# A change to a kernel

A Trainium2 kernel in raw Bass. Each change is traced through the code before it is run; then its result is given, and at the end why.

## The inputs

From the reference program:

~~~python
kernel_name = 'mk_audio_tower_d1_tok_audfeat256_r4_4c1b69'
~~~

The reference program's inputs, by name, type and shape:

~~~text
x: float32 [8, 4, 375]
L0_tok_W1: float32 [64, 4]
L0_tok_b1: float32 [64]
L0_tok_W2: float32 [64, 64]
L0_tok_b2: float32 [64]
L0_tok_W3: float32 [64, 4]
L0_tok_b3: float32 [64]
L0_tok_W4: float32 [64, 64]
L0_tok_b4: float32 [64]
L0_attn_edge_index: int32 [2, 16384]
L0_attn_edge_attr: float32 [16384, 3]
L0_attn_Wq: float32 [64, 64]
L0_attn_bq: float32 [64]
L0_attn_Wk: float32 [64, 64]
L0_attn_bk: float32 [64]
L0_attn_Wv: float32 [64, 64]
L0_attn_bv: float32 [64]
L0_attn_Wo: float32 [64, 64]
L0_attn_bo: float32 [64]
L0_attn_We: float32 [3, 8]
L0_attn_be: float32 [8]
L0_ffn_W_gat: float32 [64, 16]
L0_ffn_att_src: float32 [4, 4]
L0_ffn_att_dst: float32 [4, 4]
L0_ffn_b_gat: float32 [16]
L0_ffn_ln_gamma: float32 [16]
L0_ffn_ln_beta: float32 [16]
L0_ffn_W1: float32 [4, 64, 128]
L0_ffn_b1: float32 [4, 128]
L0_ffn_W2: float32 [4, 128, 64]
L0_ffn_b2: float32 [4, 64]
L0_ffn_edge_index: int32 [2, 262144]
~~~

## The kernel

This version passes the check below. Parts that the changes do not touch are left out, as marked.

~~~python
from contextlib import ExitStack
from itertools import chain
import numpy as np
import concourse.bass as bass
from concourse import mybir
F32 = mybir.dt.float32
F16 = mybir.dt.float16
BF16 = mybir.dt.bfloat16
I32 = mybir.dt.int32
ALU = mybir.AluOpType
ACT = mybir.ActivationFunctionType
AX = mybir.AxisListType.X
MAX_ALL = bass.bass_isa.ReduceOp.max
B, DIN, L, D = 8, 4, 375, 64
STEPS = 8
H, HD = 8, 8
M = B * L
P = 125
KT = L // P
NT = M // P
GH, EX = 4, 4
GF = GH * EX
# ... lines 23 to 31 left out
CAP = 104
OWN_PARTS, OWN_KEEP = 8, 24
RANKS = 8
# ... lines 35 to 42 stand in the diff
GROUP = 64
PART, KEEP = 128, 24
# ... lines 45 to 49 left out
NPART = JG // PART
WIDE, MORE = 1024, 16
NWIDE = JG // WIDE
KEPT = NPART * KEEP + NWIDE * MORE
HOTS = KEPT // 16
LO, HI = 64, 47
HALF_IOTA = 192
FINDS = (L + 7) // 8
RES = 2 * GH + GF
# ... lines 59 to 61 left out
MAX_ROW = BIAS_ROW + 3
MAX_PARTS = 2
ONES_ROW = 3 * H
def constants():
# ... lines 66 to 75 left out
        for part in range(3):
# ... lines 77 to 83 left out
    scale = np.ones((128, 1), np.float32)
# ... lines 85 to 94 left out
def graph_transformer_block(nc, x, w_step, w_in, w_mix, w_c,
# ... lines 96 to 100 left out
    with ctx:
        def sb(name, shape, dt=F32):
            return ctx.enter_context(nc.sbuf_tensor(name, shape, dt))
        def sem(name):
# ... lines 105 to 112 stand in the diff
        wstep = sb("wstep", [128, 128])
        win = sb("win", [128, 128])
# ... lines 115 to 118 left out
        eps = sb("eps", [128, 1])
# ... lines 120 to 124 left out
        vecs = sb("vecs", [128, 5, GF])
# ... lines 126 to 135 left out
        part = sb("part", [128, 1])
# ... lines 137 to 141 left out
        def view(first, at, shape, dt=F32):
# ... lines 143 to 152 left out
        stat = sb("stat", [128, 4, NT])
# ... lines 154 to 171 left out
        on = view(5, 9 * L, [KT, D])
# ... lines 173 to 185 left out
        bias = sb("bias", [128, KT, H])
# ... lines 187 to 204 left out
        src_idx = sb("src_idx", [128, CAP], I32)
# ... lines 206 to 213 left out
        packed_i, below_i, real_src = (search_words[:, k * REALS:(k + 1) * REALS].bitcast(I32) for k in range(3))
        real_tmp, real_tile, real_own = (hot_words[:, 2 * k * REALS:2 * (k + 1) * REALS].bitcast(F32) for k in range(3))
# ... lines 216 to 228 stand in the diff
        flags = sb("flags", [128, 6])
        clamped = sb("clamped", [128, NT])
        clampT = sb("clampT", [128, 128])
        counts = sb("counts", [HI, LO])
        node_counts = sb("node_counts", [NT, P])
        got = state[:, :, :].rearrange("p a b -> p (a b)")[:, 0:CAP * (GF + GH)].rearrange(
            "p (c f) -> p c f", f=GF + GH)
# ... lines 236 to 244 left out
        gprod = sb("gprod", [128, NT, GF])
        sums = sb("sums", [128, NT])
        lastrow = sb("lastrow", [128, GF + GH])
        ends = sb("ends", [128, NT, RES])
# ... lines 249 to 251 left out
        s1, s2, s3, s4 = (sb(f"s{k}", [128, NT, GH]) for k in range(1, 5))
# ... lines 253 to 263 left out
        wts = sb("wts", [128, 3, NT, GH])
        gnum = sb("gnum", [128, NT, GF])
        gsq = sb("gsq", [128, NT, GF])
        own_row = sb("own_row", [128, 1])
        gate = sb("gate", [128, NT, EX])
        other_num = sb("other_num", [128, NT, GF])
        other_den = sb("other_den", [128, NT, GH])
        beta = sb("beta", [128, EX])
        wins = sb("wins", [128, NT, EX])
        pairs_won = sb("pairs_won", [128, 3, NT, EX])
        hid = tok_x[:, 0:EX, :]
        pairs = view(0, 0, [B // 2, L])
        yexp = view(0, 0, [NT, EX, D])
        wide = view(3, 0, [CAP * NT])
        res = view(5, 0, [CAP, RES])
# ... lines 279 to 296 left out
        hist_done = sem("hist_done")
        counts_sunk = sem("counts_sunk")
        counts_folded = sem("counts_folded")
        counts_ready = sem("counts_ready")
# ... lines 301 to 321 left out
        var_ready = sem("var_ready")
        std_ready = sem("std_ready")
# ... lines 324 to 364 left out
        y_copied = sem("y_copied")
# ... lines 366 to 374 stand in the diff
        flags_ready = sem("flags_ready")
# ... lines 376 to 387 left out
        g_res_out = sem("g_res_out")
# ... lines 389 to 397 stand in the diff
        block = ctx.enter_context(nc.Block())
        class Own:
            def __init__(self, eng, own):
                self.eng, self.own, self.n = eng, own, 0
            def did(self, ins):
                ins.then_inc(self.own, 1)
                self.n += 1
            def settle(self):
                self.eng.wait_ge(self.own, self.n)
# ... lines 407 to 409 left out
        def if_lists_overflowed(eng, body, at_end=None):
            eng.wait_ge(over_ready, 1)
            over = eng.value_load(over_i[0:1, 0:1], min_val=0, max_val=1)
            with eng.If(over > 0):
                with eng.Fori(0, E_GAT // GROUP) as i:
                    body(i)
                if at_end:
# ... lines 417 to 427 stand in the diff
        N_WEIGHTS = 10
# ... lines 429 to 439 left out
        def order(ahead, behind=1):
# ... lines 441 to 460 left out
        def bc(ap, axis, shape):
            return ap.unsqueeze(axis).to_broadcast(shape)
# ... lines 463 to 478 left out
        def _(sp):
            sp.dma_start(tgt_i[:, :], att_tgt).then_inc(tgt_in, 16)
            for k in range(2):
                sp.dma_start(search[:, k, JA:], c_iota[:, k * HALF_IOTA:(k + 1) * HALF_IOTA]).then_inc(tgt_in, 16)
            sp.dma_start(iota[:, :], c_iota).then_inc(tgt_in, 16)
            sp.dma_start(part[:, :], c_part).then_inc(tgt_in, 16)
            sp.dma_start(dst_i, gat_dst).then_inc(edges_in, 16)
            sp.dma_start(src_i, gat_src).then_inc(edges_in, 16)
            sp.wait_ge(zeros_set, 1)
            sp.dma_start(exchange.rearrange("(p s) a -> p (s a)", p=P), own_tab[0:P, :]).then_inc(exchange_zeroed, 16)
            for a, b_ in ((sel[:, :, :, :, :], c_sel), (ext[:, :, :], c_ext), (q_ones[:, :], c_q_ones),
                          (eyeb[:, :], c_eyeb), (qk_scale[:, :], c_scale)):
                sp.dma_start(a, b_).then_inc(consts_in, 16)
            for a, b_ in ((wqk[:, :], w_qk), (wv[:, :], w_v), (wo[:, :], w_o), (wgat[:, :], w_gat),
# ... lines 493 to 496 left out
                sp.dma_start(a, b_).then_inc(weights_in, 16)
            with sp.Fori(0, B // 2) as i:
                for par in range(2):
                    for g, done in enumerate((max0_in, max1_in)):
                        sp.wait_ge(maxT_ready, 4 * i + 2 * par + g + 1)
                        for r in range(2):
                            for w in range(2):
                                to, at = 64 * w + MAX_ROW, (2 * w + r) * MAX_PARTS
                                sp.dma_start(qst[to:to + MAX_PARTS, par, 2 * g + r, :], maxT[at:at + MAX_PARTS, g, :]).then_inc(done, 16)
            sp.wait_ge(tab_ready, 1)
# ... lines 507 to 529 stand in the diff
                    flat = a.rearrange("(o p) j -> o (p j)", o=1)
                    sp.dma_start(raw_i[:, k, :], flat[:, bass.ds(i * GROUP, GROUP)].to_broadcast([128, GROUP])).then_inc(g_raw_in, 16)
# ... lines 532 to 539 stand in the diff
        @block.gpsimd
        def _(pool):
# ... lines 542 to 559 left out
            pool.tensor_scalar(f_count, src_i, float(LAST), NOT_COUNTED, ALU.is_lt, ALU.mult).then_inc(counts_keyed, 1)
# ... lines 561 to 575 left out
            def gather_rows(first, end, done):
                for c in range(first, end):
                    pool.indirect_dma_start(
                        out=got[:, c, :], out_offset=None, in_=node_rows,
                        in_offset=bass.IndirectOffsetOnAxis(ap=src_idx[:, c:c + 1], axis=0)).then_inc(done, 16)
            def gather_ends(first, end, done, table=edge_rows, idx=end_idx):
                for t in range(first, end):
                    pool.indirect_dma_start(
                        out=ends[:, t, :], out_offset=None, in_=table,
                        in_offset=bass.IndirectOffsetOnAxis(ap=idx[:, t:t + 1], axis=0)).then_inc(done, 16)
            pool.wait_ge(lists_ready, 1)
            pool.wait_ge(tab_out, 16)
            gather_rows(0, NEAR - 4, gathered)
# ... lines 589 to 592 left out
                    in_offset=bass.IndirectOffsetOnAxis(ap=pack_idx[:, k:k + 1], axis=0)).then_inc(packed_in, 16)
# ... lines 594 to 605 stand in the diff
                pool.sem_clear(done)
                pool.sem_inc(tell, 1)
            def group_rows(i):
# ... lines 609 to 611 left out
                take(pool, g_res_out, 16)
# ... lines 613 to 623 stand in the diff
                rows = slice(32 * (b // 2), 32 * (b // 2) + n)
# ... lines 625 to 630 left out
            def quarter(b, r, way):
                at = 64 * (way ^ turned(b, r - 1))
# ... lines 633 to 663 left out
            def mix_up(b, stop):
                at = 64 * turned(b, STEPS - 1)
                return pe.matmul(mixed(b), wmix[at:at + 64, :], state[at:at + 64, b, 0:L], start=False, stop=stop)
            def mix_down(b, stop):
                at = 64 - 64 * turned(b, STEPS - 1)
# ... lines 669 to 700 left out
            def pass_through(kind, par, half, i, b, made):
# ... lines 702 to 733 left out
                elif kind in ("pv0", "pv1"):
                    first = H // 2 if kind == "pv0" else 0
# ... lines 736 to 892 left out
        def _(act):
# ... lines 894 to 932 left out
            def passed(kind, par, half, i, b):
# ... lines 934 to 945 left out
                elif kind in ("q0", "q1", "q2", "q3"):
                    act.wait_ge(misc_full, 2 * half + (i + 1))
                    act.activation(qst[:, par, int(kind[1]), :], ps[:, bank, 0:L], ACT.Identity,
                                   bias=q_ones[:, 0:1]).then_inc(free, 1)
# ... lines 950 to 983 left out
            def row_stats(b, piece):
                for k in range(KT):
# ... lines 986 to 990 left out
                    else:
                        act.activation(scrap, row, ACT.Square, bias=stat[0:P, 0, t], accum_out=sums[0:P, t]).then_inc(stats_ready, 1)
# ... lines 993 to 1012 left out
            act.sem_inc(exp_done, 2)
# ... lines 1014 to 1022 left out
            def exponentials(n, out_, in_):
                act.wait_ge(exp_in, n)
                act.activation(out_, in_, ACT.Exp).then_inc(exp_out, 1)
# ... lines 1026 to 1033 left out
            def group_exponentials(i):
# ... lines 1035 to 1037 left out
                act.activation(wts[0:P, 0:2, :, :], wts[0:P, 0:2, :, :], ACT.Exp).then_inc(g_exp_out, 1)
            def other_weights():
                act.activation(wts[0:P, 1:3, :, :], wts[0:P, 1:3, :, :], ACT.Exp).then_inc(g_exp_out, 1)
            def other_weights_again():
                take(act, g_exp_in, 1)
# ... lines 1043 to 1055 stand in the diff
            did, settle = own.did, own.settle
            did(v.memset(state[:, :, 0:1], 0.0))
            v.memset(state[:, :, L + 1:L + 2], 0.0).then_inc(state_zeroed, 1)
            did(v.memset(eps[:, :], EPS))
            did(v.memset(flags[:, :], 0.0))
# ... lines 1061 to 1067 stand in the diff
                did(v.tensor_copy(search[:, k, 0:JA], tgt_i[:, :]))
            did(v.tensor_scalar(own_row[:, :], part[:, :], float(JA) / RANKS, float(JA), ALU.mult, ALU.add))
            did(v.tensor_scalar(lane_no[:, :], part[:, :], 1.0 / RANKS, None, ALU.mult))
            for k in range(PACKS):
                did(v.tensor_scalar(place_no[:, k:k + 1], part[:, :], 1.0 / RANKS, 128.0 * k - NOWHERE, ALU.mult, ALU.add))
# ... lines 1073 to 1101 left out
            def real_edges():
# ... lines 1103 to 1114 left out
                v.sem_inc(keys_done, 1)
# ... lines 1116 to 1187 left out
            def count_steps():
# ... lines 1189 to 1204 left out
                for r in range(MORE // 8):
                    at = NPART * KEEP + 8 * NWIDE * r
# ... lines 1207 to 1230 left out
            list_work = chain(lane_steps(), count_steps())
# ... lines 1232 to 1314 left out
            def owner_steps():
                v.wait_ge(table_in, 16)
                for r in range(OWN_KEEP // 8):
                    yield from eighths_round(r)
                lowest = own_some.rearrange("p (q k) -> p q k", q=OWN_PARTS)[:, :, OWN_KEEP - 1]
                did(v.tensor_reduce(flags[0:P, 1:2], lowest, AX, ALU.max))
                settle()
                for c in range(0, CAP, 8):
                    owner_round(c)
                    yield
                did(v.tensor_copy(flags[0:P, 2:3], own_list[0:P, CAP - 1:CAP]))
                settle()
                did(v.tensor_reduce(flags[:, 3:4], flags[:, 0:3], AX, ALU.max))
                settle()
                for k in (4, 5):
                    did(v.tensor_tensor(flags[:, 3:4], flags[:, 3:4], flags[:, k:k + 1], ALU.max))
                    settle()
                yield
# ... lines 1333 to 1347 stand in the diff
                v.sem_inc(ends_known, 1)
            def lanes_of_places():
                v.wait_ge(starts_done, 1)
                start, end = over_cols[0:P, 1:2], over_cols[0:P, 2:3]
                did(v.tensor_copy(start, ps[0:P, 4, 0:1]))
                did(v.tensor_tensor(end, ps[0:P, 4, 0:1], over_cols[0:P, 0:1], ALU.add))
                did(v.tensor_scalar(picks[0:P, EXTRA + 1:EXTRA + 2], ps[0:P, 4, 0:1], -NOWHERE, None, ALU.add))
# ... lines 1355 to 1364 left out
                v.sem_inc(flags_ready, 1)
# ... lines 1366 to 1385 left out
            def spread_in():
                v.wait_ge(spread_done, 1)
                half = EXTRA // 2
                for j in range(2):
                    did(v.tensor_copy(got[0:P, SPLIT + j * half:SPLIT + (j + 1) * half, :],
# ... lines 1391 to 1397 stand in the diff
                v.wait_ge(cut, 2 * b + 1)
                v.tensor_copy(parts[:, 1, :], rest[:, :]).then_inc(cut, 1)
                v.wait_ge(cut, 2 * b + 2)
                v.tensor_tensor(parts[:, 2, :], rest[:, :], parts[:, 1, :], ALU.subtract).then_inc(parts_ready, 1)
            def cut_maxima(g, b):
                v.wait_ge(max_done, b * (KT * H) + KT * (4 * g + 4))
                high, low = (nparts[0:P, g, :, :, :, c] for c in range(MAX_PARTS))
                top = negmax[0:P, :, 4 * g:4 * g + 4].rearrange("p k (r w) -> p k w r", w=2)
                v.tensor_copy(high, top).then_inc(ncut, 1)
                v.wait_ge(ncut, 2 * b + g + 1)
                v.tensor_tensor(low, top, high, ALU.subtract).then_inc(negmax_ready, 1)
            def passed(kind, par, half, i, b):
# ... lines 1410 to 1412 left out
                elif kind in ("norm0", "norm1"):
# ... lines 1414 to 1416 left out
                    v.reciprocal(rden[0:P, :, :], turned[:, :, :, HD]).then_inc(rden_ready, 1)
# ... lines 1418 to 1421 left out
                elif kind == "out":
# ... lines 1423 to 1427 left out
                    v.sem_inc(free, 1)
            def maxima(n, head, bank):
                for t in range(KT):
                    v.wait_ge(score_full, n * KT + (t + 1))
                    v.tensor_reduce(negmax[0:P, t:t + 1, head], ps[0:P, bank + t, 0:L], AX, ALU.max, negate=True).then_inc(max_done, 1)
# ... lines 1433 to 1450 left out
            def variances(first, end):
                t = slice(first * KT, end * KT)
                v.wait_ge(stats_ready, 2 * KT * end)
                v.tensor_scalar(stat[0:P, 2, t], sums[0:P, t], 1.0 / D, EPS, ALU.mult, ALU.add).then_inc(var_ready, 1)
            def normalise_again(first, end, n):
                v.wait_ge(std_ready, n)
                did(v.reciprocal(stat[0:P, 1, first * KT:end * KT], stat[0:P, 3, first * KT:end * KT]))
                settle()
                for t in range(first * KT, end * KT):
                    ins = v.tensor_scalar(xn[0:P, t, :], h[0:P, t, :], stat[0:P, 0, t:t + 1], stat[0:P, 1, t:t + 1],
                                          ALU.add, ALU.mult)
                    if t % KT == KT - 1:
                        ins.then_inc(xn_ready, 1)
            def turn(b, par, half, i, ahead, behind=1):
                for kind, k, off in order(ahead, behind):
                    if kind == "step" and ahead:
                        maxima((b + 1) * H + k, k + 1 - 2 * (k % 2), 0)
                    elif kind in ("cut0", "cut1"):
# ... lines 1469 to 1475 stand in the diff
                        passed(kind, (par + off) % 2, half, i, b + off)
                        i = i + 1
                        if not ahead and (kind, off) == ("norm1", 0):
                            normalise_again(0, SOON, 1)
# ... lines 1480 to 1486 stand in the diff
            variances(SOON, B)
# ... lines 1488 to 1490 left out
            hg = ps[0:P, 7, 0:NT * GF].rearrange("p (t f) -> p t f", t=NT)
            r16 = [P, NT, GF]
            def by_head(ap):
                return ap.rearrange("p t (h e) -> p t h e", h=GH)
# ... lines 1495 to 1499 left out
            v.sem_inc(tab_ready, 1)
            v.tensor_tensor(gprod[0:P, :, :], hg, bc(vecs[0:P, 1, :], 1, r16), ALU.mult).then_inc(gat_read, 1)
# ... lines 1502 to 1516 left out
            def hot_group(i):
                if i > 1:
                    v.wait_ge(hist_done, i - 1)
                js = slice(16 * i, 16 * i + 16)
                v.tensor_tensor(hot_lo[:, i % 2, :, :], bc(lo_h[:, js], 2, [128, 16, LO]),
                                bc(iota_ps[:, 0:LO], 1, [128, 16, LO]), ALU.is_equal)
                v.tensor_tensor(hot_hi[:, i % 2, :, :], bc(hi_h[:, js], 2, [128, 16, HI]),
                                bc(iota_ps[:, 0:HI], 1, [128, 16, HI]), ALU.is_equal).then_inc(hot_ready, 1)
            def expert_output(n):
                b, e = divmod(n, EX)
                v.wait_ge(y_full, n + EX + 1)
# ... lines 1528 to 1540 stand in the diff
            def clamped_scores():
                v.wait_ge(lastrow_in, 16)
                did(v.tensor_tensor(e_self, tab[0:P, :, GF:GF + GH], adst[0:P, :, :], ALU.add))
                settle()
                did(v.scalar_tensor_tensor(out=e_self, in0=e_self, scalar=0.2, in1=e_self, op0=ALU.mult, op1=ALU.max))
                did(v.tensor_tensor(e_clamp, adst[0:P, :, :], bc(lastrow[0:P, GF:GF + GH], 1, r4), ALU.add))
# ... lines 1547 to 1609 left out
            def ask_exp(n):
                v.sem_inc(exp_in, 1)
                v.wait_ge(exp_out, n)
            def part_sums(k, done, n, c0, c1):
                v.wait_ge(done, n)
                for step, _ in enumerate(edge_sums(c0, c1, lambda: v.wait_ge(exp_out, k))):
                    if step == 0:
                        settle()
                        v.sem_inc(exp_in, 1)
                    yield
                v.sem_inc(res_ready, 1)
# ... lines 1621 to 1627 stand in the diff
            hot_group(0)
# ... lines 1629 to 1631 left out
            v.tensor_reduce(flag_row[0:1, 0:1], ps[0:1, 5, 0:128], AX, ALU.max).then_inc(over_own, 1)
# ... lines 1633 to 1635 left out
            v.sem_inc(y_copied, 2)
            for n in range(ROUNDS):
                expert_output(n)
                if n + 1 < HOTS:
# ... lines 1640 to 1642 left out
                if n == SPREAD:
# ... lines 1644 to 1664 stand in the diff
            did(v.tensor_copy(clamped[0:P, :], ps[0:P, 7, 320:320 + NT]))
# ... lines 1666 to 1668 left out
            did(v.tensor_reduce(beta[0:P, :], vecs[0:P, 4, :].rearrange("p (h e) -> p e h", h=GH), AX, ALU.add))
# ... lines 1670 to 1676 stand in the diff
                v.sem_inc(g_exp_in, 1)
                take(v, g_exp_out, 1)
            r4 = [P, NT, GH]
            def group_sums(i):
                v.sem_clear(vec)
                own.n = 0
                v.sem_inc(g_next, 1)
# ... lines 1684 to 1723 left out
                v.sem_inc(g_lists, 1)
# ... lines 1725 to 1728 left out
                v.sem_inc(g_res, 1)
# ... lines 1730 to 1744 left out
                for part_, k in ((acc, 0), (ends, 1)):
                    did(v.tensor_tensor(part_[0:P, :, GH:2 * GH], part_[0:P, :, GH:2 * GH], wts[0:P, k, :, :], ALU.mult))
                    did(v.tensor_tensor(by_head(part_[0:P, :, 2 * GH:RES]), by_head(part_[0:P, :, 2 * GH:RES]),
                                        bc(wts[0:P, k, :, :], 3, [P, NT, GH, EX]), ALU.mult))
                settle()
                did(v.tensor_tensor(acc[0:P, :, GH:RES], acc[0:P, :, GH:RES], ends[0:P, :, GH:RES], ALU.add))
                settle()
            counted = own.n
# ... lines 1753 to 1758 stand in the diff
                did(v.memset(acc[0:P, :, 0:GH], NEG))
# ... lines 1760 to 1764 left out
                did(v.tensor_copy(ends[0:P, :, :], acc[0:P, :, :]))
                did(v.memset(has_real[0:P, :], 1.0))
                settle()
                clamped_scores()
# ... lines 1769 to 1855 stand in the diff
            L0_attn_edge_index, L0_attn_edge_attr, L0_attn_Wq, L0_attn_bq, L0_attn_Wk, L0_attn_bk, L0_attn_Wv,
# ... lines 1857 to 1908 left out
~~~

## The check

Each version is built for the chip and then run in the instruction-level simulator with its race detector on. The run must end, and the outputs must be finite and agree with the reference within bounds. A version can fail by a data race, a semaphore race, a deadlock, NaN or inf, wrong values, a read of memory that it has not written, or a refusal by the build. The simulator fills memory that was never written with NaN and refuses most reads of bytes that still belong to an earlier tile. The race detector takes semaphore waits and drains, with what follows from them, as order. Queue order serves between TensorE's matmuls and transposes, except in the row-tile case below; on another engine it does not order a compute instruction's write after an earlier compute instruction's read, whatever the distance. It also counts as data races, when nothing orders them, two engines on one PSUM bank and 32-partition quadrant, reads included; two matmuls from different row tiles of one tiling mode into one bank and quadrant; and two Pool instructions in which different Q7 cores both read or both write the same 16 partitions, the cores being counted from each operand's start partition. A wait on an engine's compute instruction covers its earlier compute instructions. Most reads of SBUF or PSUM bytes last written under another tensor's name are refused, padding included.

## Change 1, to the kernel above

~~~diff
--- before.py
+++ after.py
@@ -35,8 +35,8 @@
 SLOTS = 128 * RANKS
 SRC_BITS, TILE_BITS = 12, 5
 SKIP = float(P * SLOTS + 72000)
-NEAR, SPLIT = 52, 76
-TOP, MID = 14, 8
+NEAR, SPLIT = 60, 76
+TOP, MID = 11, 7
 EXTRA = CAP - SPLIT
 PACKS = 2
 NOWHERE = 1000.0
@@ -105,8 +105,7 @@
             return ctx.enter_context(nc.semaphore(name))
         exchange = nc.dram_tensor("exchange", (P * SLOTS, 1), F32, kind="Internal").ap()
         node_rows = nc.dram_tensor("node_rows", (M, GF + GH), F32, kind="Internal").ap()
-        near_rows = nc.dram_tensor("near_rows", (P * NEAR, RES), F32, kind="Internal").ap()
-        middle_rows = nc.dram_tensor("middle_rows", (P * SPLIT, RES), F32, kind="Internal").ap()
+        part_rows = nc.dram_tensor("part_rows", (P * CAP, RES), F32, kind="Internal").ap()
         count_rows = nc.dram_tensor("count_rows", (HI * LO, 1), F32, kind="Internal").ap()
         edge_rows = nc.dram_tensor("edge_rows", (P * CAP, RES), F32, kind="Internal").ap()
         ps = ctx.enter_context(nc.psum_tensor("ps", [128, 8, 512], F32))
@@ -216,13 +215,12 @@
         low_i, code_i = (spare[:, k * KEPT:(k + 1) * KEPT].bitcast(I32) for k in (2, 3))
         node_i = search[:, :, :].rearrange("p a b -> p (a b)")[:, 0:KEPT].bitcast(I32)
         endf = sb("endf", [128, 2, NT])
-        near_idx = sb("near_idx", [128, NT], I32)
-        middle_idx = sb("middle_idx", [128, NT], I32)
+        part_idx = sb("part_idx", [128, NT], I32)
         pack_idx = sb("pack_idx", [128, PACKS], I32)
         lane_no = sb("lane_no", [128, 1])
         place_no = sb("place_no", [128, PACKS])
         place_col = sb("place_col", [128, PACKS])
-        over_cols = sb("over_cols", [128, 3])
+        over_cols = sb("over_cols", [128, 6])
         end_idx = sb("end_idx", [128, NT], I32)
         has_real = sb("has_real", [128, NT])
         ones_of = sb("ones_of", [128, NT])
@@ -366,9 +364,8 @@
         exp_in = sem("exp_in")
         exp_out = sem("exp_out")
         res_ready = sem("res_ready")
-        near_out = sem("near_out")
-        middle_out = sem("middle_out")
-        late_out = sem("late_out")
+        rows_out = sem("rows_out")
+        ends_late = sem("ends_late")
         ends_in = sem("ends_in")
         out_ready = sem("out_ready")
         out_done = sem("out_done")
@@ -389,9 +386,6 @@
         g_ends_in = sem("g_ends_in")
         ones_set = sem("ones_set")
         xT_ones_set = sem("xT_ones_set")
-        gates_ready = sem("gates_ready")
-        act_weighed = sem("act_weighed")
-        pool_weighed = sem("pool_weighed")
         cut = sem("cut")
         ncut = sem("ncut")
         rden_ready = sem("rden_ready")
@@ -417,11 +411,11 @@
                     at_end()
         SOON = B - 2
         ROUNDS_AHEAD = 3
-        PIECES = {2: (2, 0, 0, 1, 3, 0, 1, 0), 1: (1, 0, 1, 1, 3, 1, 1, 0), 0: (3, 3, 3, 3, 3, 3, 3, 3)}
+        PIECES = {2: (2, 0, 0, 1, 2, 0, 1, 0), 1: (1, 0, 1, 1, 3, 1, 1, 0), 0: (3, 3, 3, 3, 3, 3, 3, 3)}
         ROUNDS = B * EX
-        SPREAD = 16
-        NEAR_EXP, MID_EXP, LATE_EXP = 20, 27, 29
-        FOLD = 29
+        SPREAD = 19
+        NEAR_EXP, MID_EXP, LATE_EXP = 23, 27, 29
+        FOLD = 27
         N_CONSTS = 5
         TOK_ORDER = (0, 2, 4, 6, 1, 3, 5, 7)
         C_BANK, VAR_BANK = (0, 1, 3, 4), (5, 2, 5, 2)
@@ -507,23 +501,18 @@
             sp.dma_start(node_rows.rearrange("(t p) f -> p t f", p=P), tab[0:P, :, :]).then_inc(tab_out, 16)
             sp.wait_ge(tab_out, 16)
             sp.dma_start(lastrow[:, :], node_rows[LAST:LAST + 1, :].to_broadcast([128, GF + GH])).then_inc(lastrow_in, 16)
-            def rows_of(table):
-                return table.rearrange("(p c) f -> p c f", p=P)
-            near, middle, late = slice(0, NEAR), slice(NEAR, SPLIT), slice(SPLIT, CAP)
+            def part_out(c0, c1):
+                sp.dma_start(part_rows[P * c0:P * c1, :].rearrange("(p c) f -> p c f", p=P), res[0:P, c0:c1, :]).then_inc(rows_out, 16)
             sp.wait_ge(res_ready, 1)
-            sp.dma_start(rows_of(near_rows), res[0:P, near, :]).then_inc(near_out, 16)
-            sp.wait_ge(near_out, 16)
-            sp.dma_start(rows_of(middle_rows)[:, near, :], res[0:P, near, :]).then_inc(middle_out, 16)
-            sp.dma_start(rows_of(edge_rows)[:, near, :], res[0:P, near, :]).then_inc(late_out, 16)
+            part_out(0, NEAR)
             sp.wait_ge(res_ready, 2)
-            sp.dma_start(rows_of(middle_rows)[:, middle, :], res[0:P, middle, :]).then_inc(middle_out, 16)
-            sp.dma_start(rows_of(edge_rows)[:, middle, :], res[0:P, middle, :]).then_inc(late_out, 16)
-            sp.wait_ge(res_ready, 3)
-            sp.dma_start(rows_of(edge_rows)[:, late, :], res[0:P, late, :]).then_inc(late_out, 16)
+            part_out(NEAR, SPLIT)
             sp.wait_ge(counts_ready, 1)
             sp.dma_start(count_rows.rearrange("(h l) a -> h (l a)", h=HI), counts[:, :]).then_inc(counts_out, 16)
             sp.wait_ge(counts_out, 16)
             sp.dma_start(node_counts[:, :], count_rows[0:M, :].rearrange("(t p) a -> t (p a)", p=P)).then_inc(counts_in, 16)
+            sp.wait_ge(res_ready, 3)
+            part_out(SPLIT, CAP)
             def group_in(i):
                 take(sp, g_next, 1)
                 for k, a in enumerate((gat_src, gat_dst)):
@@ -532,8 +521,7 @@
                 take(sp, g_res, 1)
                 sp.dma_start(edge_rows.rearrange("(p c) f -> p c f", p=P), res[0:P, :, :]).then_inc(g_res_out, 16)
             if_lists_overflowed(sp, group_in)
-            for half in range(2):
-                t = slice(half * NT // 2, (half + 1) * NT // 2)
+            for half, t in enumerate((slice(TOP, NT), slice(0, TOP))):
                 sp.wait_ge(out_ready, half + 1)
                 sp.dma_start(out.rearrange("b (k p) d -> p (b k) d", p=P)[:, t, :], h[0:P, t, :]).then_inc(out_done, 16)
             sp.wait_ge(out_done, 32)
@@ -594,12 +582,9 @@
             gather_rows(NEAR - 4, NEAR, gathered)
             gather_rows(NEAR, SPLIT, gathered_mid)
             pool.wait_ge(ends_known, 1)
-            pool.wait_ge(near_out, 16)
-            gather_ends(TOP, NT, ends_in, near_rows, near_idx)
-            pool.wait_ge(middle_out, 32)
-            gather_ends(MID, TOP, ends_in, middle_rows, middle_idx)
-            pool.wait_ge(late_out, 48)
-            gather_ends(0, MID, ends_in)
+            for n, (first, end, c1, done) in enumerate(((TOP, NT, NEAR, ends_in), (MID, TOP, SPLIT, ends_late), (0, MID, CAP, ends_late))):
+                pool.wait_ge(rows_out, 16 * (n + 1))
+                gather_ends(first, end, done, part_rows[0:P * c1, :], part_idx)
             def landed(done, n, tell):
                 pool.wait_ge(done, 16 * n)
                 pool.dma_reset(range(done.num, done.num + 1))
@@ -613,11 +598,6 @@
                 gather_ends(0, NT, g_ends_gathered)
                 landed(g_ends_gathered, NT, g_ends_in)
             if_lists_overflowed(pool, group_rows)
-            pool.wait_ge(gates_ready, 1)
-            for half, e in ((0, 3), (1, 3)):
-                t = slice(half * NT // 2, (half + 1) * NT // 2)
-                pool.tensor_tensor(yexp[0:P, t, e, :], yexp[0:P, t, e, :], bc(gate[0:P, t, e], 2, [P, NT // 2, D]),
-                                   ALU.mult).then_inc(pool_weighed, 1)
         @block.tensor
         def _(pe):
             def ones_and_x(b, n):
@@ -1043,13 +1023,11 @@
                 other_weights()
             exponentials(4, wts[0:P, 1:3, :, :], wts[0:P, 1:3, :, :])
             if_lists_overflowed(act, group_exponentials, other_weights_again)
-            exponentials(5, wts[0:P, 0:2, :, :], wts[0:P, 0:2, :, :])
-            act.wait_ge(var_ready, 3)
-            act.activation(stat[0:P, 3, :], stat[0:P, 0, :], ACT.Sqrt, scale=1.0 / GF, bias=eps[0:P, 0:1]).then_inc(std_ready, 1)
-            exponentials(6, gate[0:P, :, :], gate[0:P, :, :])
-            act.wait_ge(gates_ready, 1)
-            for t in range(NT):
-                act.activation(yexp[0:P, t, 2, :], yexp[0:P, t, 2, :], ACT.Copy, scale=gate[0:P, t, 2:3]).then_inc(act_weighed, 1)
+            for k, t in enumerate((slice(TOP, NT), slice(0, TOP))):
+                exponentials(5 + 2 * k, wts[0:P, 0:2, t, :], wts[0:P, 0:2, t, :])
+                act.wait_ge(var_ready, 3 + k)
+                act.activation(stat[0:P, 3, t], stat[0:P, 0, t], ACT.Sqrt, scale=1.0 / GF, bias=eps[0:P, 0:1]).then_inc(std_ready, 1)
+                exponentials(6 + 2 * k, gate[0:P, t, :], gate[0:P, t, :])
         @block.vector
         def _(v):
             own = Own(v, vec)
@@ -1061,7 +1039,7 @@
             did(v.memset(ones_of[:, :], 1.0))
             did(v.memset(biasT[:, :], 1.0))
             did(v.memset(adst_e[:, :, :], 0.0))
-            for idx in (src_idx, end_idx, near_idx, middle_idx):
+            for idx in (src_idx, end_idx, part_idx):
                 did(v.memset(idx[:, :], 0))
             v.wait_ge(tgt_in, 80)
             for k in range(2):
@@ -1333,15 +1311,26 @@
                 decode()
                 v.sem_inc(lists_ready, 1)
             def nearer_ends():
-                did(v.tensor_scalar(over_cols[0:P, 1:2], part[0:P, :], float(NEAR) / RANKS, None, ALU.mult))
-                did(v.tensor_scalar(over_cols[0:P, 2:3], part[0:P, :], float(SPLIT) / RANKS, None, ALU.mult))
+                at = s1[0:P, :, 0]
+                did(v.tensor_scalar(over_cols[0:P, 3:4], part[0:P, :], float(NEAR) / RANKS, None, ALU.mult))
+                did(v.tensor_scalar(over_cols[0:P, 4:5], part[0:P, :], float(SPLIT - 2 * NEAR) / RANKS, float((P - 1) * NEAR), ALU.mult, ALU.add))
+                did(v.tensor_scalar(over_cols[0:P, 5:6], part[0:P, :], float(EXTRA + NEAR - SPLIT) / RANKS, float((P - 1) * (SPLIT - NEAR)),
+                                    ALU.mult, ALU.add))
+                did(v.tensor_scalar(at[:, TOP:NT], endf[0:P, 1, TOP:NT], float(NEAR - 1), None, ALU.min))
+                did(v.tensor_scalar(at[:, MID:TOP], endf[0:P, 1, MID:TOP], float(SPLIT - 1), None, ALU.min))
+                did(v.tensor_copy(at[:, 0:MID], endf[0:P, 1, 0:MID]))
                 did(v.tensor_scalar(over_cols[0:P, 0:1], endf[0:P, 0, 0:1], -float(SPLIT), 0.0, ALU.add, ALU.max))
                 did(v.tensor_copy(picks[0:P, 0:EXTRA], src_idx[0:P, SPLIT:CAP]))
                 did(v.tensor_copy(picks[0:P, EXTRA:EXTRA + 1], lane_no[0:P, :]))
                 settle()
                 v.tensor_scalar(below_me[0:P, 0:P], iota[0:P, 0:P], lane_no[0:P, 0:1], None, ALU.is_gt).then_inc(extra_counted, 1)
-                did(v.tensor_scalar(near_idx[0:P, :], endf[0:P, 1, :], float(NEAR - 1), over_cols[0:P, 1:2], ALU.min, ALU.add))
-                did(v.tensor_scalar(middle_idx[0:P, :], endf[0:P, 1, :], float(SPLIT - 1), over_cols[0:P, 2:3], ALU.min, ALU.add))
+                in_middle, in_last = s1[0:P, :, 1], s1[0:P, :, 2]
+                did(v.tensor_scalar(in_middle, at, float(NEAR), over_cols[0:P, 4:5], ALU.is_ge, ALU.mult))
+                did(v.tensor_scalar(in_last, at, float(SPLIT), over_cols[0:P, 5:6], ALU.is_ge, ALU.mult))
+                settle()
+                did(v.scalar_tensor_tensor(out=at, in0=at, scalar=over_cols[0:P, 3:4], in1=in_middle, op0=ALU.add, op1=ALU.add))
+                settle()
+                did(v.tensor_tensor(part_idx[0:P, :], at, in_last, ALU.add))
                 did(v.tensor_scalar(flags[0:P, 0:1], endf[0:P, 0, TOP:TOP + 1], float(NEAR), None, ALU.is_gt))
                 did(v.tensor_scalar(flags[0:P, 1:2], endf[0:P, 0, MID:MID + 1], float(SPLIT), None, ALU.is_gt))
                 settle()
@@ -1391,7 +1380,7 @@
                                       ps[0:P, 4 + j, 192:192 + half * (GF + GH)].rearrange("p (c f) -> p c f", f=GF + GH)))
                 settle()
                 v.sem_inc(spread_read, 1)
-            list_work = chain(list_work, owner_steps())
+            own_work = chain(list_work, owner_steps())
             def make_parts(b, written):
                 v.wait_ge(*written)
                 v.tensor_tensor(rest[:, :], qk32[:, :], parts[:, 0, :], ALU.subtract).then_inc(cut, 1)
@@ -1469,7 +1458,7 @@
                         cut_maxima(int(kind[3]), b + off)
                     elif kind == "extra":
                         for _ in range(PIECES[ahead][k]):
-                            next(list_work, None)
+                            next(list_work if ahead == 2 else own_work, None)
                         if not ahead and k == H - 1:
                             variances(0, SOON)
                     elif kind not in PRIVATE:
@@ -1480,7 +1469,7 @@
             for q in range(B // 2):
                 v.wait_ge(*freed(0, row_at[q]))
             turns(v, turn, unrolled=True)
-            for _ in list_work:
+            for _ in own_work:
                 pass
             v.wait_ge(even_free, (N_SHARED + 1) // 2)
             v.wait_ge(odd_free, N_SHARED // 2)
@@ -1528,13 +1517,6 @@
                 v.tensor_tensor(yexp[0:P, b * KT:(b + 1) * KT, e, :],
                                 ps[0:P, 4 + e % 2, 0:KT * D].rearrange("p (k d) -> p k d", k=KT),
                                 bc(b2s[0:P, e, :], 1, [P, KT, D]), ALU.add).then_inc(y_copied, 1)
-            def differences(first, end):
-                v.wait_ge(y_copied, end * EX + 2)
-                t = slice(first * KT, end * KT)
-                for e in range(1, EX):
-                    did(v.tensor_tensor(yexp[0:P, t, e, :], yexp[0:P, t, e, :], yexp[0:P, t, 0, :], ALU.subtract))
-                    yield
-                did(v.tensor_tensor(h[0:P, t, :], h[0:P, t, :], yexp[0:P, t, 0, :], ALU.add))
             r4 = [P, NT, GH]
             r44 = [P, NT, GH, EX]
             e_self, e_clamp, e_real, mask = (s[0:P, :, :] for s in (s1, s2, s3, s4))
@@ -1621,7 +1603,6 @@
             near = part_sums(1, gathered, 16 * NEAR, 0, NEAR)
             middle = part_sums(2, gathered_mid, 16 * (SPLIT - NEAR), NEAR, SPLIT)
             late = part_sums(3, spread_read, 1, SPLIT, CAP)
-            most, rest_ = differences(0, 6), differences(6, B)
             targets = NT // 2
             segment_ends()
             nearer_ends()
@@ -1644,21 +1625,22 @@
                     spread_rows()
                     next(near)
                     spread_in()
-                elif SPREAD < n <= SPREAD + 3:
-                    next(near, None)
-                elif 23 <= n <= 26:
+                elif n == SPREAD + 1:
+                    for _ in near:
+                        pass
+                elif n == 23:
+                    next(middle)
+                elif 24 <= n < 27:
                     next(middle, None)
-                    if n == 26:
-                        next(late)
-                elif n > 26:
+                elif n >= 27:
                     next(late, None)
-                    if n == 27:
-                        v.wait_ge(hist_done, HOTS)
-                        v.tensor_copy(clampT[0:2 * HI, :], ps[0:2 * HI, 7, 0:2 * LO]).then_inc(counts_sunk, 1)
-                    if n == FOLD + 1:
-                        v.wait_ge(counts_folded, 1)
-                        v.tensor_copy(counts[:, :], ps[0:HI, 7, 256:256 + LO]).then_inc(counts_ready, 1)
-            for work in (near, middle, late, most, rest_):
+                if n == HOTS:
+                    v.wait_ge(hist_done, HOTS)
+                    v.tensor_copy(clampT[0:2 * HI, :], ps[0:2 * HI, 7, 0:2 * LO]).then_inc(counts_sunk, 1)
+                elif n == FOLD + 1:
+                    v.wait_ge(counts_folded, 1)
+                    v.tensor_copy(counts[:, :], ps[0:HI, 7, 256:256 + LO]).then_inc(counts_ready, 1)
+            for work in (middle, late):
                 for _ in work:
                     pass
             v.wait_ge(counts_turned, 1)
@@ -1670,7 +1652,7 @@
             did(v.tensor_copy(wins[0:P, :, :], bc(iota[0:P, 0:EX], 1, [P, NT, EX])))
             settle()
             did(v.tensor_scalar(beta[0:P, :], beta[0:P, :], 1.0 / GH, None, ALU.mult))
-            v.wait_ge(ends_in, 16 * NT)
+            v.wait_ge(ends_in, 16 * (NT - TOP))
             settle()
             def ask_group_exp():
                 settle()
@@ -1753,6 +1735,7 @@
             v.wait_ge(over_ready, 1)
             over = v.value_load(over_i[0:1, 0:1], min_val=0, max_val=1)
             with v.If(over > 0):
+                v.wait_ge(ends_late, 16 * TOP)
                 did(v.memset(acc[0:P, :, :], 0.0))
                 did(v.memset(clamped[0:P, :], 0.0))
                 settle()
@@ -1769,87 +1752,89 @@
                 other_sums(ask_group_exp)
                 v.sem_inc(vec, counted - own.n)
             own.n = counted
-            did(v.tensor_tensor(e_real, ends[0:P, :, 0:GH], bc(endf[0:P, 1, :], 2, r4), ALU.add))
+            def finish(k, t):
+                n = t.stop - t.start
+                some4, some16, some44 = [P, n, GH], [P, n, GF], [P, n, GH, EX]
+                real, top, other = e_real[:, t, :], e_clamp[:, t, :], mask[:, t, :]
+                did(v.tensor_tensor(real, ends[0:P, t, 0:GH], bc(endf[0:P, 1, t], 2, some4), ALU.add))
+                settle()
+                did(v.tensor_tensor(top, other, real, ALU.max))
+                settle()
+                for m, e_ in enumerate((real, other)):
+                    did(v.tensor_tensor(wts[0:P, m, t, :], e_, top, ALU.subtract))
+                settle()
+                v.sem_inc(exp_in, 1)
+                v.wait_ge(exp_out, 5 + 2 * k)
+                did(v.tensor_tensor(real, ends[0:P, t, GH:2 * GH], wts[0:P, 0, t, :], ALU.mult))
+                did(v.tensor_tensor(other_den[0:P, t, :], other_den[0:P, t, :], wts[0:P, 1, t, :], ALU.mult))
+                did(v.tensor_tensor(by_head(gnum[0:P, t, :]), by_head(ends[0:P, t, 2 * GH:RES]), bc(wts[0:P, 0, t, :], 3, some44), ALU.mult))
+                settle()
+                did(v.scalar_tensor_tensor(out=real, in0=real, scalar=1e-16, in1=other_den[0:P, t, :], op0=ALU.add, op1=ALU.add))
+                did(v.tensor_tensor(by_head(gprod[0:P, t, :]), by_head(other_num[0:P, t, :]), bc(wts[0:P, 1, t, :], 3, some44), ALU.mult))
+                settle()
+                did(v.reciprocal(real, real))
+                did(v.tensor_tensor(gnum[0:P, t, :], gnum[0:P, t, :], gprod[0:P, t, :], ALU.add))
+                settle()
+                did(v.tensor_tensor(by_head(gnum[0:P, t, :]), by_head(gnum[0:P, t, :]), bc(real, 3, some44), ALU.mult))
+                settle()
+                did(v.tensor_tensor(gnum[0:P, t, :], gnum[0:P, t, :], bc(vecs[0:P, 2, :], 1, some16), ALU.add))
+                settle()
+                did(v.tensor_reduce(stat[0:P, 0, t], gnum[0:P, t, :], AX, ALU.add))
+                settle()
+                did(v.scalar_tensor_tensor(out=gnum[0:P, t, :], in0=bc(stat[0:P, 0, t], 2, some16), scalar=-1.0 / GF, in1=gnum[0:P, t, :],
+                                           op0=ALU.mult, op1=ALU.add))
+                settle()
+                did(v.tensor_tensor(gsq[0:P, t, :], gnum[0:P, t, :], gnum[0:P, t, :], ALU.mult))
+                settle()
+                v.tensor_reduce(stat[0:P, 0, t], gsq[0:P, t, :], AX, ALU.add).then_inc(var_ready, 1)
+                did(v.tensor_tensor(gprod[0:P, t, :], gnum[0:P, t, :], bc(vecs[0:P, 3, :], 1, some16), ALU.mult))
+                settle()
+                did(v.tensor_reduce(s1[0:P, t, :], gprod[0:P, t, :].rearrange("p t (h e) -> p t e h", h=GH), AX, ALU.add))
+                v.wait_ge(std_ready, 3 + k)
+                did(v.reciprocal(stat[0:P, 1, t], stat[0:P, 3, t]))
+                settle()
+                sc = s2[0:P, t, :]
+                did(v.tensor_tensor(s1[0:P, t, :], s1[0:P, t, :], bc(stat[0:P, 1, t], 2, some4), ALU.mult))
+                settle()
+                did(v.scalar_tensor_tensor(out=sc, in0=s1[0:P, t, :], scalar=1.0 / GH, in1=bc(beta[0:P, :], 1, some4),
+                                           op0=ALU.mult, op1=ALU.add))
+                settle()
+                did(v.tensor_reduce(stat[0:P, 0, t], sc, AX, ALU.max))
+                settle()
+                v.tensor_tensor(gate[0:P, t, :], sc, bc(stat[0:P, 0, t], 2, some4), ALU.subtract).then_inc(exp_in, 1)
+                for d in range(1, EX):
+                    did(v.tensor_tensor(pairs_won[0:P, d - 1, t, 0:EX - d], sc[:, :, 0:EX - d], sc[:, :, d:EX], ALU.is_ge))
+                for d in range(1, EX):
+                    won = pairs_won[0:P, d - 1, t, 0:EX - d]
+                    settle()
+                    did(v.tensor_tensor(wins[0:P, t, 0:EX - d], wins[0:P, t, 0:EX - d], won, ALU.add))
+                    settle()
+                    did(v.tensor_tensor(wins[0:P, t, d:EX], wins[0:P, t, d:EX], won, ALU.subtract))
+                settle()
+                did(v.tensor_scalar(s3[0:P, t, :], wins[0:P, t, :], 2.0, None, ALU.is_ge))
+                settle()
+                v.wait_ge(exp_out, 6 + 2 * k)
+                did(v.tensor_tensor(gate[0:P, t, :], gate[0:P, t, :], s3[0:P, t, :], ALU.mult))
+                settle()
+                did(v.tensor_reduce(stat[0:P, 0, t], gate[0:P, t, :], AX, ALU.add))
+                settle()
+                did(v.reciprocal(stat[0:P, 1, t], stat[0:P, 0, t]))
+                settle()
+                did(v.tensor_tensor(gate[0:P, t, :], gate[0:P, t, :], bc(stat[0:P, 1, t], 2, some4), ALU.mult))
+                settle()
+                for e in range(EX):
+                    for j in range(t.start, t.stop):
+                        ins = v.scalar_tensor_tensor(out=h[0:P, j, :], in0=yexp[0:P, j, e, :], scalar=gate[0:P, j, e:e + 1],
+                                                     in1=h[0:P, j, :], op0=ALU.mult, op1=ALU.add)
+                        if e < EX - 1 or j < t.stop - 1:
+                            did(ins)
+                        else:
+                            ins.then_inc(out_ready, 1)
+                    settle()
+            finish(0, slice(TOP, NT))
+            v.wait_ge(ends_late, 16 * TOP)
             settle()
-            did(v.tensor_tensor(e_clamp, mask, e_real, ALU.max))
-            settle()
-            for k, e_ in enumerate((e_real, mask)):
-                did(v.tensor_tensor(wts[0:P, k, :, :], e_, e_clamp, ALU.subtract))
-            settle()
-            v.sem_inc(exp_in, 1)
-            v.wait_ge(exp_out, 5)
-            did(v.tensor_tensor(e_real, ends[0:P, :, GH:2 * GH], wts[0:P, 0, :, :], ALU.mult))
-            did(v.tensor_tensor(other_den[0:P, :, :], other_den[0:P, :, :], wts[0:P, 1, :, :], ALU.mult))
-            did(v.tensor_tensor(by_head(gnum[0:P, :, :]), by_head(ends[0:P, :, 2 * GH:RES]), bc(wts[0:P, 0, :, :], 3, r44), ALU.mult))
-            settle()
-            did(v.scalar_tensor_tensor(out=e_real, in0=e_real, scalar=1e-16, in1=other_den[0:P, :, :], op0=ALU.add, op1=ALU.add))
-            did(v.tensor_tensor(by_head(gprod[0:P, :, :]), by_head(other_num[0:P, :, :]), bc(wts[0:P, 1, :, :], 3, r44), ALU.mult))
-            settle()
-            did(v.reciprocal(e_real, e_real))
-            did(v.tensor_tensor(gnum[0:P, :, :], gnum[0:P, :, :], gprod[0:P, :, :], ALU.add))
-            settle()
-            did(v.tensor_tensor(by_head(gnum[0:P, :, :]), by_head(gnum[0:P, :, :]), bc(e_real, 3, r44), ALU.mult))
-            settle()
-            did(v.tensor_tensor(gnum[0:P, :, :], gnum[0:P, :, :], bc(vecs[0:P, 2, :], 1, r16), ALU.add))
-            settle()
-            did(v.tensor_reduce(stat[0:P, 0, :], gnum[0:P, :, :], AX, ALU.add))
-            settle()
-            did(v.scalar_tensor_tensor(out=gnum[0:P, :, :], in0=bc(stat[0:P, 0, :], 2, r16), scalar=-1.0 / GF, in1=gnum[0:P, :, :],
-                                       op0=ALU.mult, op1=ALU.add))
-            settle()
-            did(v.tensor_tensor(gsq[0:P, :, :], gnum[0:P, :, :], gnum[0:P, :, :], ALU.mult))
-            settle()
-            v.tensor_reduce(stat[0:P, 0, :], gsq[0:P, :, :], AX, ALU.add).then_inc(var_ready, 1)
-            did(v.tensor_tensor(gprod[0:P, :, :], gnum[0:P, :, :], bc(vecs[0:P, 3, :], 1, r16), ALU.mult))
-            settle()
-            did(v.tensor_reduce(s1[0:P, :, :], gprod[0:P, :, :].rearrange("p t (h e) -> p t e h", h=GH), AX, ALU.add))
-            v.wait_ge(std_ready, 3)
-            did(v.reciprocal(stat[0:P, 1, :], stat[0:P, 3, :]))
-            settle()
-            sc = s2[0:P, :, :]
-            did(v.tensor_tensor(s1[0:P, :, :], s1[0:P, :, :], bc(stat[0:P, 1, :], 2, r4), ALU.mult))
-            settle()
-            did(v.scalar_tensor_tensor(out=sc, in0=s1[0:P, :, :], scalar=1.0 / GH, in1=bc(beta[0:P, :], 1, r4),
-                                       op0=ALU.mult, op1=ALU.add))
-            settle()
-            did(v.tensor_reduce(stat[0:P, 0, :], sc, AX, ALU.max))
-            settle()
-            v.tensor_tensor(gate[0:P, :, :], sc, bc(stat[0:P, 0, :], 2, [P, NT, EX]), ALU.subtract).then_inc(exp_in, 1)
-            for d in range(1, EX):
-                did(v.tensor_tensor(pairs_won[0:P, d - 1, :, 0:EX - d], sc[:, :, 0:EX - d], sc[:, :, d:EX], ALU.is_ge))
-            for d in range(1, EX):
-                won = pairs_won[0:P, d - 1, :, 0:EX - d]
-                settle()
-                did(v.tensor_tensor(wins[0:P, :, 0:EX - d], wins[0:P, :, 0:EX - d], won, ALU.add))
-                settle()
-                did(v.tensor_tensor(wins[0:P, :, d:EX], wins[0:P, :, d:EX], won, ALU.subtract))
-            settle()
-            did(v.tensor_scalar(s3[0:P, :, :], wins[0:P, :, :], 2.0, None, ALU.is_ge))
-            settle()
-            v.wait_ge(exp_out, 6)
-            did(v.tensor_tensor(gate[0:P, :, :], gate[0:P, :, :], s3[0:P, :, :], ALU.mult))
-            settle()
-            did(v.tensor_reduce(stat[0:P, 0, :], gate[0:P, :, :], AX, ALU.add))
-            settle()
-            did(v.reciprocal(stat[0:P, 1, :], stat[0:P, 0, :]))
-            settle()
-            v.tensor_tensor(gate[0:P, :, :], gate[0:P, :, :], bc(stat[0:P, 1, :], 2, [P, NT, EX]), ALU.mult).then_inc(gates_ready, 1)
-            v.wait_ge(gates_ready, 1)
-            halves = [slice(half * NT // 2, (half + 1) * NT // 2) for half in range(2)]
-            for t in halves:
-                did(v.tensor_tensor(yexp[0:P, t, 1, :], yexp[0:P, t, 1, :], bc(gate[0:P, t, 1], 2, [P, NT // 2, D]), ALU.mult))
-            for half, e in ((0, 1), (1, 1), (0, 3), (0, 2), (1, 3), (1, 2)):
-                    t = halves[half]
-                    settle()
-                    if e == 2:
-                        v.wait_ge(act_weighed, (half + 1) * (NT // 2))
-                    elif e == 3:
-                        v.wait_ge(pool_weighed, half + 1)
-                    ins = v.tensor_tensor(h[0:P, t, :], h[0:P, t, :], yexp[0:P, t, e, :], ALU.add)
-                    if e != 2:
-                        did(ins)
-                    else:
-                        ins.then_inc(out_ready, 1)
+            finish(1, slice(0, TOP))
 _ARGS = ("x", "w_step", "w_in", "w_mix", "w_c", "att_tgt", "att_attr", "w_qk", "w_v", "w_o", "w_e",
          "w_gat", "att_vec", "w1", "b2", "w2", "gat_src", "gat_dst")
 def layouts(x, L0_tok_W1, L0_tok_b1, L0_tok_W2, L0_tok_b2, L0_tok_W3, L0_tok_b3, L0_tok_W4, L0_tok_b4,
~~~

### Trace

**Step 1. Hunks in order.**
- `NEAR` 52→60, `TOP, MID` 14, 8→11, 7. `EXTRA` stays 28.
- `near_rows` and `middle_rows` become one DRAM tensor, `part_rows` (P*CAP rows).
- `near_idx` and `middle_idx` become `part_idx`. `over_cols` grows to 6 columns.
- `near_out`, `middle_out`, `late_out` become one semaphore `rows_out`; `ends_late` is new; `gates_ready`, `act_weighed`, `pool_weighed` go.
- `PIECES`, `SPREAD`, `NEAR_EXP` and `FOLD` are retimed.
- SP: three `part_out` DMAs; the counts DMAs move before the third. Output slices become [11,24) and [0,11).
- Pool: gathers from prefixes of `part_rows`, signalling `ends_in` or `ends_late`; its gate multiply goes.
- ACT: the last exponentials and Sqrt run per slice; its weighting goes.
- Vector: index arithmetic in `s1`, `own_work`, a retimed rounds loop, no `differences`, and `finish` called twice.

**Step 2. Index arithmetic.** Does `part_idx` name the right row? `part/RANKS` is lane p, as in `lane_no`. For at<60: at + 60p, the `(p c)` layout of rows 0..7499. For 60≤at<76 the addition is p(76-120) + 124·60, giving 16p + at + 7440 = 7500 + 16p + (at-60). For at≥76 a further p(28+60-76) + 124·16 gives 28p + at + 9424 = 9500 + 28p + (at-76). All three regions match. The minima 59 and 75 keep tiles [11,24) and [7,11) inside the table slices 0:7500 and 0:9500. Settles stand between `at`, `in_middle`, the fused add and `part_idx`, and another precedes the flag reductions ahead of `ends_known`. Correct.

**Step 3. Scratch.** `at`, `in_middle` and `in_last` lie in `s1`, where `e_self` also lives. `clamped_scores` writes `e_self` before reading it. Its ordinary call site is left out, so nothing is charged here. `over_cols` columns 3:6 do not meet columns 1:3 of `lanes_of_places`.

**Step 4. `own_work`.** `chain(list_work, owner_steps())` shares the inner iterator. Turns with `ahead == 2` draw only from the inner one; later turns and the drain `for _ in own_work` consume the rest. No step is lost.

**Step 5. Rounds.** Vector starts `near` at n=19 and drains it at n=20; ACT serves it at 23, three ahead of 20. Before, the second step came at 17 and ACT served it at 20: the same distance. `middle` starts at 23 and still gets four calls by 26. `late` starts at 27, and ACT's third exponential stands at 29. `counts_sunk` comes at n=HOTS and `counts_folded` is awaited at 28, with FOLD 27. The PE lines and the value of JG are left out, so the fold distance cannot be settled; `SPREAD` being common to both suggests no cycle.

**Step 6. SP order.** Moving `counts_ready` before `res_ready` 3 puts the waits for `counts_ready` and `counts_out` ahead of the third DMA. Vector produces the counts at n=28 without waiting on `rows_out`, so no cycle appears there.

**Step 7. `rows_out`.** SP issues:
`sp.wait_ge(res_ready, 1)`, `part_out(0, NEAR)`,
`sp.wait_ge(res_ready, 2)`, `part_out(NEAR, SPLIT)`,
then the counts, `res_ready` 3, and `part_out(SPLIT, CAP)`. Each adds 16 to `rows_out`.
Pool waits `16 * (n + 1)`: 16, 32, 48.
Can the wait for 16 be met by other increments than the first DMA's? SP never waits on `rows_out`, and the old `sp.wait_ge(near_out, 16)` is gone. Could Vector delay `res_ready` 2 until the first DMA has landed? `middle` waits `gathered_mid` and `exp_out`. `gathered_mid` is signalled by gathers that Pool issues before its first `rows_out` wait; `exp_out` comes from ACT, and no printed wait there concerns `part_rows`. Vector's wait on `ends_in` stands after all rounds, after `middle` has signalled. So DMA 2 can be issued with DMA 1 in flight.
The third DMA waits on `counts_ready`, `counts_out` and `res_ready` 3; none of these says DMA 1 or 2 landed.

**Step 8. Does the shared SP queue order them?** The Trainium skill's DMA page says that completion is not FIFO per issuing engine, and that with two DMAs in flight on one semaphore a threshold for the earlier one can pass on the later one's engine completions; it asks for one semaphore per in-flight slot. Counts such as 8 from DMA 1 and 8 from DMA 2 make 16 while some lanes of rows 0..7499 have not landed. Pool then gathers tiles 11..23 from them. The same applies to the wait for 32 with the third DMA. Only the wait for 48 is a total. The old form had a single DMA on `near_out`, a total of two for `middle_out`, 32, and a total of three for `late_out`, 48. The fault is therefore new: different increments can meet a wait.

**Step 9. `ends_in`, `ends_late`.** Thirteen gathers meet `16 * (NT - TOP)`; four plus seven meet `16 * TOP`. Both are totals. The If body waits on `ends_late` before overwriting `ends`, and that follows `rows_out` 48, which covers the reads of `res`.

**Step 10. `finish`.** Counts: `var_ready` 3 and 4 after two `variances`; `std_ready` 3, 4; `exp_in` and `exp_out` 5 to 8, in the order ACT serves them. Slices [11,24) and [0,11) are disjoint in `s1` to `s4`, `stat`, `gate`, `wins` and `h`. `yexp` is read without a `y_copied` wait, but settles on later Vector instructions cover the earlier copies. Each expert pass over `h` is followed by a settle, and the last instruction's `out_ready` covers the earlier ones for the output DMA. The sum of gated experts replaces the difference form, since the gates are normalised to sum to one.

**Step 11. Weighing.** The arithmetic, `finish` and the totals close. The retimed fold stays unseen but resembles the old timing. The one printed fault is `rows_out`: partial thresholds over three DMAs that nothing separates. A detector of semaphore order should report it at Pool's wait for 16, before any data race on `part_rows`. The forecast is a semaphore race; a pass would need the simulator to treat same-queue DMA completions as ordered.

Verdict before the run: it fails with a semaphore race (chance of passing: 24 in 100).

### Result

The version failed with a semaphore race.

~~~text
SemaphoreRace: SP (I-120) increments semaphore 190:rows_out from 16 to 32 and is not ordered after Pool (I-748)'s wait for it >= 16, which can be met by SP (I-118) (incremented it to 16) and also by this update: on hardware the wait may pass after either.
~~~

## Trying a fix

Steps 7 and 8 found it: SP's I-118 is `part_out(0, NEAR)`, I-120 is `part_out(NEAR, SPLIT)`, and Pool's I-748 is the wait for 16 on `rows_out`. Each DMA needs its own semaphore; the third and the wait for 32 share the slip.

~~~diff
--- before.py
+++ after.py
@@ -365,5 +365,5 @@
         exp_out = sem("exp_out")
         res_ready = sem("res_ready")
-        rows_out = sem("rows_out")
+        rows_out = [sem(f"rows_out{k}") for k in range(3)]
         ends_late = sem("ends_late")
         ends_in = sem("ends_in")
@@ -502,10 +502,10 @@
             sp.wait_ge(tab_out, 16)
             sp.dma_start(lastrow[:, :], node_rows[LAST:LAST + 1, :].to_broadcast([128, GF + GH])).then_inc(lastrow_in, 16)
-            def part_out(c0, c1):
-                sp.dma_start(part_rows[P * c0:P * c1, :].rearrange("(p c) f -> p c f", p=P), res[0:P, c0:c1, :]).then_inc(rows_out, 16)
+            def part_out(k, c0, c1):
+                sp.dma_start(part_rows[P * c0:P * c1, :].rearrange("(p c) f -> p c f", p=P), res[0:P, c0:c1, :]).then_inc(rows_out[k], 16)
             sp.wait_ge(res_ready, 1)
-            part_out(0, NEAR)
+            part_out(0, 0, NEAR)
             sp.wait_ge(res_ready, 2)
-            part_out(NEAR, SPLIT)
+            part_out(1, NEAR, SPLIT)
             sp.wait_ge(counts_ready, 1)
             sp.dma_start(count_rows.rearrange("(h l) a -> h (l a)", h=HI), counts[:, :]).then_inc(counts_out, 16)
@@ -513,5 +513,5 @@
             sp.dma_start(node_counts[:, :], count_rows[0:M, :].rearrange("(t p) a -> t (p a)", p=P)).then_inc(counts_in, 16)
             sp.wait_ge(res_ready, 3)
-            part_out(SPLIT, CAP)
+            part_out(2, SPLIT, CAP)
             def group_in(i):
                 take(sp, g_next, 1)
@@ -584,5 +584,5 @@
             pool.wait_ge(ends_known, 1)
             for n, (first, end, c1, done) in enumerate(((TOP, NT, NEAR, ends_in), (MID, TOP, SPLIT, ends_late), (0, MID, CAP, ends_late))):
-                pool.wait_ge(rows_out, 16 * (n + 1))
+                pool.wait_ge(rows_out[n], 16)
                 gather_ends(first, end, done, part_rows[0:P * c1, :], part_idx)
             def landed(done, n, tell):
~~~

Each semaphore receives one DMA's 16, so no other increment can meet its wait. Pool passes all three in turn, and each gather's table prefix is covered by the waits already passed. Two semaphores are added where the change had removed six and added two, so the count stays below the old one. The remaining risk is a second fault in the retimed rounds or `finish`, hidden so far and partly resting on left-out lines. Chance of passing: 82 in 100.

The patched version passed the check.

The run confirms that the three totals of 16 close the race; the patched version was not run on a chip. It cures the fault and keeps the overlap of the DMAs at the price of two more semaphores. The try's "Each DMA needs its own semaphore" is too strong: SP could instead wait on `rows_out` for 16 before `part_out(NEAR, SPLIT)` and for 32 before `part_out(SPLIT, CAP)`, giving up overlap. No other place needs mending in the printed lines.

## Why change 1 failed

The Trainium skill's DMA page sets the rule: a semaphore counts the completions of up to 16 engines, so with two DMAs in flight on it, the earlier one's threshold can pass on the later one's increments. The kernel before the change was protected by totals of 16, 32 and 48 on separate semaphores.

A chip could be harmed: the same page records stale partitions on trn2 from a shared semaphore, so tiles 11 to 23 could gather rows that have not landed.

The trace in hindsight. Steps 7 and 8 decided it: they show no order between the first two DMAs and a threshold that both can meet. One detail of step 2 is false: in `nearer_ends` no flag reductions stand ahead of `ends_known`. The two flag lines there are `tensor_scalar` comparisons, and the settle in question follows them, directly before `ends_known`. The verdict does not rest on it. Step 8's example of 8 and 8 does not fit these DMAs: their 125 partitions go over at most five engines, so at least 11 of each DMA's 16 are posted at issue, and the wait for 16 can pass on these alone. Its conclusion holds.

Step 5's fold distance, step 3's scratch reuse in `s1` and step 11's "resembles the old timing" rested on left-out lines. The patched version keeps the new index arithmetic, the retimed rounds and both `finish` calls, so its run showed no fault from them under the check.

To carry over. When separate completion semaphores are merged into one with stepped thresholds, check for each threshold that every increment it does not count is ordered after that wait, or after the increments that the wait counts. A threshold without such an order can be met by the wrong DMA's increments; the total of all of them needs no such order.
